# A change to a kernel

A Trainium2 kernel in raw Bass. Each change is traced through the code before it is run; then its result is given, and at the end why.

## The inputs

From the reference program:

~~~python
kernel_name = 'mk_cond_seq_d1_seqx_r2_3b6518'
_drawn_inputs = setup_inputs
def setup_inputs(seed: int=0):
    np.random.seed(seed)
    _w = jnp.asarray
    def _rec_inputs():
        import jax
        import jax.numpy as jnp
        _rk = jax.random.key(seed)
        x = -0.000125 + 0.9999 * jax.random.normal(jax.random.fold_in(_rk, 1), (4, 1024, 1024), jnp.float32)
        _lenS = 1024 - jax.random.randint(jax.random.fold_in(_rk, 7), (4,), 0, max(1, 1024 // 4) + 1, jnp.int32)
        _lenS2 = 1024 - jax.random.randint(jax.random.fold_in(_rk, 8), (4,), 0, max(1, 1024 // 4) + 1, jnp.int32)
        cond_2048 = 0.00782532 + 1.00527 * jax.random.normal(jax.random.fold_in(_rk, 11), (4, 1024), jnp.float32)
        return (x, cond_2048)
    x, cond_2048 = _rec_inputs()
    def _L0_cond_setup():
        import jax, jax.numpy as jnp
        import numpy as np
        B, T, LATENT, FFN, TEMB = (4, 2048, 128, 512, 1024)
        D = 8 * LATENT
        LN_EPS = 1e-05
        def _layernorm(h, g, b):
            mu = jnp.mean(h, axis=-1, keepdims=True)
            var = jnp.mean(jnp.square(h - mu), axis=-1, keepdims=True)
            return (h - mu) * jax.lax.rsqrt(var + LN_EPS) * g + b
        key = jax.random.key(seed)
        ks = jax.random.split(key, 12)
        s1 = 1.0 / np.sqrt(LATENT)
        s2 = 1.0 / np.sqrt(FFN)
        sd = 1.0 / np.sqrt(D)
        st = 1.0 / np.sqrt(TEMB)
        return {'x': jax.random.normal(ks[0], (B, T, D), dtype=jnp.float32), 'emb': jax.random.normal(ks[1], (B, TEMB), dtype=jnp.float32), 'W1': jax.random.uniform(ks[2], (8, LATENT, FFN), jnp.float32, -s1, s1), 'b1': jax.random.uniform(ks[3], (8, FFN), jnp.float32, -s1, s1), 'W2': jax.random.uniform(ks[4], (8, FFN, LATENT), jnp.float32, -s2, s2), 'b2': jax.random.uniform(ks[5], (8, LATENT), jnp.float32, -s2, s2), 'emb_W': jax.random.uniform(ks[6], (TEMB, 2 * D), jnp.float32, -st, st), 'emb_b': jax.random.uniform(ks[7], (2 * D,), jnp.float32, -st, st), 'ln_g': jnp.ones((D,), jnp.float32), 'ln_b': jnp.zeros((D,), jnp.float32), 'out_W': jax.random.uniform(ks[8], (D, D), jnp.float32, -sd, sd), 'out_b': jax.random.uniform(ks[9], (D,), jnp.float32, -sd, sd)}
    _L0_cond_all = _L0_cond_setup()
    _L0_cond_in = {k: v for k, v in _L0_cond_all.items() if k in ('W1', 'b1', 'W2', 'b2', 'emb_W', 'emb_b', 'ln_g', 'ln_b', 'out_W', 'out_b')}
    del _L0_cond_all
    return {'x': x, 'cond_2048': cond_2048, 'L0_cond_W1': _L0_cond_in['W1'], 'L0_cond_b1': _L0_cond_in['b1'], 'L0_cond_W2': _L0_cond_in['W2'], 'L0_cond_b2': _L0_cond_in['b2'], 'L0_cond_emb_W': _L0_cond_in['emb_W'], 'L0_cond_emb_b': _L0_cond_in['emb_b'], 'L0_cond_ln_g': _L0_cond_in['ln_g'], 'L0_cond_ln_b': _L0_cond_in['ln_b'], 'L0_cond_out_W': _L0_cond_in['out_W'], 'L0_cond_out_b': _L0_cond_in['out_b']}
def setup_inputs(seed=0):
    import zlib
    import numpy as np
    out = dict(_drawn_inputs(seed))
    spreads = {'L0_cond_ln_g': (1.0, 0.2), 'L0_cond_ln_b': (0.0, 0.1)}
    factors = {'L0_cond_emb_b': 6.371, 'L0_cond_out_b': 3.407}
    for name, (base, spread) in spreads.items():
        noise = np.random.default_rng([zlib.crc32(name.encode()), seed]).standard_normal(out[name].shape)
        drawn = base * np.exp(spread * noise) if base else spread * noise
        out[name] = jnp.asarray(drawn.astype(out[name].dtype))
    for name, factor in factors.items():
        out[name] = (out[name] * factor).astype(out[name].dtype)
    return out
~~~

## The kernel

This version passes the check below. Parts that the changes do not touch are left out, as marked.

~~~python
from contextlib import ExitStack
import concourse.bass as bass
from concourse import mybir
P = 128
F32 = mybir.dt.float32
F32R = mybir.dt.float32r
ALU = mybir.AluOpType
ACT = mybir.ActivationFunctionType
BANK = 512
LN_EPS = 1e-5
def cond_ffn_program(nc, x, xT, vectors, W1, W2, emb_W, out_W, out_b, out):
    B, T, D = x.shape
    G, L, FF = W1.shape
    C = FF // P
    KE = emb_W.shape[0] // P
    NE = emb_W.shape[1] // P
    TA = 2 * BANK
    NT = B * T // TA
    TP = 2 * P
    NP = B * T // TP
    PT = TA // TP
    QN = 2 * NP
    HG = G // 2
    assert L == P and D == G * L and T == TA and D == 2 * BANK and C == 4 and G == 8 and NT == 4
    LATE = range(HG, G)
    ORDER = [(g, t) for g in range(HG) for t in range(NT)] + [(g, t) for t in range(NT) for g in LATE]
    N = len(ORDER)
    M = N * C
    ITEM_OF = {it: n for n, it in enumerate(ORDER)}
    FIRST_ITEM = [min(ITEM_OF[g, t] for t in range(NT)) for g in range(G)]
    LAST_ITEM = [max(ITEM_OF[g, t] for t in range(NT)) for g in range(G)]
    Y0_ITEM = ITEM_OF[G - 1, 0]
    WS = 4
    LOADS = [("W", 0), ("W", 1), ("O", 0), ("W", 2), ("O", 1), ("O", 2), ("W", 3), ("O", 3), ("W", 4), ("O", 4),
             ("W", 5), ("O", 5), ("W", 6), ("O", 6), ("W", 7), ("O", 7)]
    SPLIT_ITEM = [None, 1, 2, 3, 5, 6, 7, 8, 9, 10, 11, 12, 13, 14, 16, 19]
    LOAD_OF = {u: j for j, u in enumerate(LOADS)}
    SPLIT_AT = {n: j for j, n in enumerate(SPLIT_ITEM) if n is not None}
    EMB_ITEM = [4 + 2 * r for r in range(KE)]
    TURN_ITEM = 20
    MEAN_ITEM = {23: 0, 25: 1}
    VAR_ITEM = {26: 0, 28: 1}
    MEAN_OF = {(p - 2, 0, 7): p for p in range(2, NP)}
    VAR_OF = {(p - 2, 1, 7): p for p in range(2, NP)}
    def act_rounds(m):
        return m % C in (3, 0)
    ROUNDED = [sum(act_rounds(q) == act_rounds(m) for q in range(m + 1)) for m in range(M)]
    y_scratch = nc.dram_tensor("y_scratch", [NP, P, G, TP], F32, kind="Internal").ap()
    R_B1 = 0
    R_B2 = R_B1 + G * C
    R_EB = R_B2 + G
    R_G = R_EB + NE
    R_B = R_G + G
    R_C = R_B + G
    ROWS = R_C + B * KE
    assert vectors.shape[1] == ROWS
    with ExitStack() as ctx:
        KB = 1024
        BASE = 33 * 512
        def at(name, shape, offset, dt=F32):
            return nc.alloc_sbuf_tensor_at(name, shape, dt, offset=BASE + offset)
        def sem(name):
            return ctx.enter_context(nc.semaphore(name))
        psum = ctx.enter_context(nc.psum_tensor("psum", [P, 8, BANK], F32))
        oW_hi = at("oW_hi", [P, G, D], 0, F32R)
        oW_lo = at("oW_lo", [P, G, D], 32 * KB, F32R)
        S0 = 64 * KB
        ident = at("ident", [P, P], S0)
        ones_r = at("ones_r", [P, P], S0 + 512, F32R)
        cols = at("cols", [P, ROWS], S0 + 1024)
        emb_rows = at("emb_rows", [P, BANK], S0 + 1536)
        cond_silu = at("cond_silu", [P, KE, 32], S0 + 3584)
        emb = at("emb", [P, NE, B], S0 + 4608)
# ... lines 74 to 84 left out
        rstd0 = at("rstd0", [P, TP], S0 + 1536)
        R0 = S0 + 10752
        emb_raw = at("emb_raw", [P, 2 * D], R0)
        wraw = at("wraw", [P, 2, 2 * FF], R0 + 8 * KB)
        W = at("W", [P, WS, 4, FF], R0 + 16 * KB, F32R)
        xT_raw = at("xT_raw", [P, 2, TA], R0 + 48 * KB)
        xT_hi = at("xT_hi", [P, 2, TA], R0 + 56 * KB, F32R)
        xT_lo = at("xT_lo", [P, 2, TA], R0 + 64 * KB, F32R)
        g_raw = at("g_raw", [P, 2, TA], R0 + 72 * KB)
        g_hi = at("g_hi", [P, 2, TA], R0 + 80 * KB, F32R)
        g_lo = at("g_lo", [P, 2, TA], R0 + 88 * KB, F32R)
        y_stage = at("y_stage", [P, 2, TA], R0 + 96 * KB)
        yb0 = at("yb0", [P, G, TP], R0)
        tanh0 = at("tanh0", [P, G, TP], R0 + 8 * KB)
        s_lo0 = at("s_lo0", [P, G, TP], R0 + 8 * KB, F32R)
        s_hi1 = at("s_hi1", [P, G, TP], R0 + 16 * KB, F32R)
        s_lo1 = at("s_lo1", [P, G, TP], R0 + 24 * KB, F32R)
        res = at("res", [P, 4, D], R0 + 48 * KB)
        yb2 = at("yb2", [P, G, TP], R0 + 64 * KB)
        yb1 = at("yb1", [P, G, TP], R0 + 104 * KB)
        sq = at("sq", [P, G, TP], R0 + 112 * KB)
        out_b_all = at("out_b_all", [P, D], R0 + 120 * KB)
        s_hi0 = at("s_hi0", [P, G, TP], R0 + 124 * KB, F32R)
        yb = (yb0, yb1, yb2)
        s_hi = (s_hi0, s_hi1)
        s_lo = (s_lo0, s_lo1)
        W1_HI, W1_LO, W2_HI, W2_LO = range(4)
        ident_zeroed = sem("ident_zeroed")
        ident_ready = sem("ident_ready")
        ones_set = sem("ones_set")
# ... lines 115 to 151 left out
        var_copied = sem("var_copied")
        std_done = sem("std_done")
        rstd_done = sem("rstd_done")
        normed = sem("normed")
        y0_halved = sem("y0_halved")
        y0_tanh = sem("y0_tanh")
        y0_silu = sem("y0_silu")
        silu_done = sem("silu_done")
        shi_done = sem("shi_done")
        slo_done = sem("slo_done")
        proj_done = sem("proj_done")
        out_b_landed = sem("out_b_landed")
        res_landed = [sem(f"res_landed{s}") for s in range(4)]
        res_biased = sem("res_biased")
        out_ready = sem("out_ready")
        out_stored = [sem(f"out_stored{s}") for s in range(4)]
        def pair(b):
            return psum[:, b:b + 2, :].rearrange("p b n -> p (b n)")
        def ring(m):
            return pair(2 * (m % 2))
        def y_psum(n):
            return pair(4 + 2 * (n % 2))
        def small(n):
            return psum[:, 4 + 2 * ((n + 1) % 2)]
        def proj(q):
            return pair(2 * (q % 2))
        mean_ps = psum[:, 4, 0:TP]
        rstd_ps = psum[:, 5, 0:TP]
        var_ps = psum[:, 7, 0:TP]
        def half_of(h):
            return slice(h * HG, (h + 1) * HG)
        oW_rows = out_W.rearrange("(g p) n -> g p n", p=P)
        emb_in = emb_W.rearrange("(r p) n -> r p n", p=P)
        x_rows = x.rearrange("b (s p) d -> (b s) p d", p=P)
        out_rows = out.rearrange("b (s p) d -> (b s) p d", p=P)
        block = ctx.enter_context(nc.Block())
        @block.sync
        def _(sp):
            def load_x(n):
                g, t = ORDER[n]
                sp.dma_start(xT_raw[:, n % 2], xT[t, g]).then_inc(x_landed[n % 2], 16)
            def load_raw(j):
                kind, g = LOADS[j]
                s = j % 2
                if kind == "W":
                    sp.dma_start(wraw[:, s, 0:FF], W1[g]).then_inc(wraw_landed[s], 16)
                    sp.dma_start(wraw[:, s, FF:2 * FF].rearrange("p (c l) -> p c l", c=C),
                                 W2[g].rearrange("(c p) l -> p c l", p=P)).then_inc(wraw_landed[s], 16)
                else:
                    for h in range(2):
                        half = slice(h * FF, (h + 1) * FF)
                        sp.dma_start(wraw[:, s, half], oW_rows[g, :, half]).then_inc(wraw_landed[s], 16)
            def load_emb(r):
                sp.dma_start(emb_raw[:], emb_in[r]).then_inc(emb_landed, 16)
            def load_y(p):
                sp.dma_start(yb[p % 3][:], y_scratch[p]).then_inc(y_landed[p % 3], 16)
            def load_res(q):
                sp.dma_start(res[:, q % 4], x_rows[q]).then_inc(res_landed[q % 4], 16)
            for h in range(2):
                part = slice(h * BANK, (h + 1) * BANK)
                sp.dma_start(xT_raw[:, 0, part], xT[0, 0, :, part]).then_inc(x0_landed[h], 16)
            sp.dma_start(cols[:], vectors).then_inc(vec_landed, 16)
            load_x(1)
            load_raw(1)
            load_emb(0)
            for n in range(N):
                if n + 2 < N:
                    sp.wait_ge(xlo_done, n + 1)
                    load_x(n + 2)
                j = 0 if n == 0 else SPLIT_AT.get(n - 1)
                if j == 0:
                    sp.wait_ge(w_split, 2)
                    load_raw(2)
                if n - 1 in SPLIT_AT and SPLIT_AT[n - 1] + 2 < len(LOADS):
                    sp.wait_ge(w_split, 2 * (SPLIT_AT[n - 1] + 1))
                    load_raw(SPLIT_AT[n - 1] + 2)
                if n - 1 in EMB_ITEM[:-1]:
                    r = EMB_ITEM.index(n - 1) + 1
                    sp.wait_ge(emb_chunk, r)
                    load_emb(r)
                if n == Y0_ITEM + 1:
                    sp.dma_start(out_b_all[:], out_b.rearrange("(o d) -> o d", o=1).to_broadcast([P, D])
                                 ).then_inc(out_b_landed, 16)
                    sp.wait_ge(emb_chunk, KE)
                    for s in range(2):
                        sp.wait_ge(y_stored[s], 16 * len(range(s, Y0_ITEM + 1, 2)))
                    for p in range(2):
                        load_y(p)
                if n == N - 1:
                    sp.wait_ge(slo_done, 2)
                    load_y(3)
                    sp.wait_ge(s1_done, M)
                    load_y(2)
                    for q in range(2):
                        load_res(q)
                sp.wait_ge(y_staged, n + 1)
                g, t = ORDER[n]
                sp.dma_start(y_scratch[PT * t:PT * t + PT, :, g].rearrange("h p t -> p h t"),
                             y_stage[:, n % 2].rearrange("p (h t) -> p h t", h=PT)).then_inc(y_stored[n % 2], 16)
            for q in range(2, 4):
                load_res(q)
            for s in range(2):
                sp.wait_ge(y_stored[s], 16 * (N // 2))
            for q in range(QN):
                if q < QN - 1:
                    sp.wait_ge(out_ready, q + 1)
                    sp.dma_start(out_rows[q], res[:, q % 4]).then_inc(out_stored[q % 4], 16)
                else:
                    for h in range(2):
                        half = slice(h * BANK, (h + 1) * BANK)
                        sp.wait_ge(out_ready, QN + h)
                        sp.dma_start(out_rows[q, :, half], res[:, q % 4, half]).then_inc(out_stored[q % 4], 16)
                if q % 2 == 0 and q // 2 + 4 < NP:
                    p = q // 2 + 4
                    sp.wait_ge(slo_done, 2 * (p - 3) + 2)
                    load_y(p)
                if q >= 1 and q + 3 < QN:
                    sp.wait_ge(out_stored[(q - 1) % 4], 16 * ((q - 1) // 4 + 1))
                    load_res(q + 3)
            for s in range(4):
                sp.wait_ge(out_stored[s], 16 * (QN // 4 + (s == (QN - 1) % 4)))
        @block.gpsimd
        def _(pool):
            nc.gpsimd.memset(ident[:], 0.0).then_inc(ident_zeroed, 1)
            pool.wait_ge(ident_zeroed, 1)
            nc.gpsimd.affine_select(out=ident[:], in_=ident[:], compare_op=ALU.not_equal, fill=1.0,
                                    base=0, pattern=[[-1, P]], channel_multiplier=1).then_inc(ident_ready, 1)
            pool.wait_ge(out_b_landed, 16)
            for q in range(QN):
                if q == 0:
                    pool.wait_ge(rstd_done, 2)
                else:
                    pool.wait_ge(proj_done, q)
                pool.wait_ge(res_landed[q % 4], 16 * (q // 4 + 1))
                nc.gpsimd.tensor_tensor(res[:, q % 4], res[:, q % 4], out_b_all[:], ALU.add).then_inc(res_biased, 1)
        @block.scalar
        def _(act):
            act.dma_start(wraw[:, 0, 0:FF], W1[0]).then_inc(w1_landed, 16)
            act.dma_start(wraw[:, 0, FF:2 * FF].rearrange("p (c l) -> p c l", c=C),
                          W2[0].rearrange("(c p) l -> p c l", p=P)).then_inc(w2_landed, 16)
            nc.scalar.preload_act_table(ACT.Silu)
            def round_x(n):
                act.wait_ge(x_landed[n % 2], 16 * ((n + n % 2) // 2))
                nc.scalar.copy(xT_hi[:, n % 2], xT_raw[:, n % 2]).then_inc(xhi_done, 1)
            def gelu(m):
                n, c = divmod(m, C)
                act.wait_ge(s1_done, m + 1)
                if m >= 2:
                    act.wait_ge(glo_done, m - 1)
                k = ORDER[n][0] * C + c
                nc.scalar.activation(g_raw[:, m % 2], ring(m), ACT.Gelu,
                                     bias=cols[:, R_B1 + k:R_B1 + k + 1]).then_inc(gelu_done, 1)
                if act_rounds(m):
                    act.wait_ge(gelu_done, m + 1)
                    if m >= 2:
                        act.wait_ge(s2_done, m - 1)
                    nc.scalar.copy(g_hi[:, m % 2], g_raw[:, m % 2]).then_inc(ghi_act, 1)
            def stage_y(n):
                g = ORDER[n][0]
                act.wait_ge(s2_done, C * n + C)
                if n >= 2:
                    act.wait_ge(y_stored[n % 2], 16 * (n // 2))
                nc.scalar.activation(y_stage[:, n % 2], y_psum(n), ACT.Identity,
                                     bias=cols[:, R_B2 + g:R_B2 + g + 1]).then_inc(y_staged, 1)
            def square(p, h):
                act.wait_ge(centred, 2 * p + h + 1)
                if p == 1:
                    act.wait_ge(var_tree, 3)
                nc.scalar.activation(sq[:, half_of(h)], yb[p % 3][:, half_of(h)], ACT.Square).then_inc(squared, 1)
            def round_s(p, h):
                if p >= 2:
                    act.wait_ge(proj_done, 2 * p - 2)
                nc.scalar.copy(s_hi[p % 2][:, half_of(h)], yb[p % 3][:, half_of(h)]).then_inc(shi_done, 1)
            def root(p, var):
                nc.scalar.preload_act_table(ACT.Sqrt)
                if p < 2:
                    act.wait_ge(var_copied, p + 1)
                act.wait_ge(var_done, p + 1)
                if p >= 1:
                    act.wait_ge(rstd_done, p)
                nc.scalar.activation(std[:], var, ACT.Sqrt, bias=eps[:]).then_inc(std_done, 1)
            def tanh_y0(h):
                act.wait_ge(y0_halved, (h + 1) * HG)
                nc.scalar.activation(tanh0[:, half_of(h)], yb0[:, half_of(h)], ACT.Tanh).then_inc(y0_tanh, 1)
            def round_y0(h):
                act.wait_ge(y0_silu, h + 1)
                round_s(0, h)
            for h in range(2):
                part = slice(h * BANK, (h + 1) * BANK)
                act.wait_ge(x0_landed[h], 16)
                nc.scalar.copy(xT_hi[:, 0, part], xT_raw[:, 0, part]).then_inc(xhi_done if h else x0_hi, 1)
            act.wait_ge(vec_landed, 16)
            act.wait_ge(cond_zeroed, 1)
            nc.scalar.activation(cond_silu[:, :, 0:B], cols[:, R_C:R_C + B * KE].rearrange("p (b k) -> p k b", b=B),
                                 ACT.Silu).then_inc(silu_cond_done, 1)
# ... lines 347 to 349 left out
            for m in range(M):
                n, c = divmod(m, C)
                if m == 0:
                    round_x(1)
                if c == 2 and n + 2 < N:
                    round_x(n + 2)
                if (n, c) == (27, 0):
# ... lines 357 to 371 left out
                    tanh_y0(1)
                if (n, c) == (30, 1):
                    round_y0(0)
                if (n, c) == (30, 2):
                    round_y0(1)
                if c == C - 1 and n < N - 1:
                    stage_y(n)
            root(1, total1[:])
            nc.scalar.preload_act_table(ACT.Silu)
            stage_y(N - 1)
            for i in range(NP - 1):
                p = i + 1
                for h in range(2):
                    act.wait_ge(normed, 2 * p + h + 1)
                    for g in range(h * HG, (h + 1) * HG):
                        b = p // PT
                        nc.scalar.activation(yb[p % 3][:, g], yb[p % 3][:, g], ACT.Silu, scale=mod_a[:, b, g:g + 1],
                                             bias=mod_c[:, b, g:g + 1]).then_inc(silu_done, 1)
                    act.wait_ge(silu_done, G * i + (h + 1) * HG)
                    round_s(p, h)
                if p + 1 < NP:
                    square(p + 1, 0)
                    square(p + 1, 1)
                    root(p + 1, var_ps)
                    nc.scalar.preload_act_table(ACT.Silu)
        @block.vector
        def _(dve):
            nc.vector.memset(emb_rows[:], 0.0).then_inc(emb_copied, 1)
            nc.vector.memset(cond_silu[:], 0.0).then_inc(cond_zeroed, 1)
            nc.vector.memset(std[:, 0:P], 1.0 / D).then_inc(ones_set, 1)
            nc.vector.memset(eps[:], LN_EPS).then_inc(ones_set, 1)
            dve.wait_ge(ones_set, 2)
            nc.vector.tensor_copy(ones_r[:], std[:, 0:P]).then_inc(ones_ready, 1)
            def split_raw(j, h):
                kind, g = LOADS[j]
                half = slice(h * FF, (h + 1) * FF)
                if kind == "W":
                    hi, lo = W[:, g % WS, 2 * h], W[:, g % WS, 2 * h + 1]
                    if g >= WS:
                        dve.wait_ge(s2_done, C * (LAST_ITEM[g - WS] + 1))
                else:
                    hi, lo = oW_hi[:, g, half], oW_lo[:, g, half]
                if j == 0:
                    dve.wait_ge(w2_landed if h else w1_landed, 16)
                else:
                    dve.wait_ge(wraw_landed[j % 2], 32 * sum(q % 2 == j % 2 for q in range(1, j + 1)))
                raw = wraw[:, j % 2, half]
                nc.vector.tensor_copy(hi, raw).then_inc(w_rounded, 1)
                dve.wait_ge(w_rounded, 2 * j + h + 1)
                nc.vector.tensor_tensor(lo, raw, hi.bitcast(F32), ALU.subtract).then_inc(w_split, 1)
            split_raw(0, 0)
            for h in range(2):
                part = slice(h * BANK, (h + 1) * BANK)
                dve.wait_ge(xhi_done if h else x0_hi, 1)
                nc.vector.tensor_tensor(xT_lo[:, 0, part], xT_raw[:, 0, part], xT_hi[:, 0, part].bitcast(F32),
                                        ALU.subtract).then_inc(xlo_done if h else x0_lo, 1)
            split_raw(0, 1)
            def rest_x(n):
                dve.wait_ge(xhi_done, n + 1)
                nc.vector.tensor_tensor(xT_lo[:, n % 2], xT_raw[:, n % 2], xT_hi[:, n % 2].bitcast(F32),
                                        ALU.subtract).then_inc(xlo_done, 1)
            def split_gelu(m):
                if act_rounds(m):
                    dve.wait_ge(ghi_act, ROUNDED[m])
                else:
                    dve.wait_ge(gelu_done, m + 1)
                    if m >= 2:
                        dve.wait_ge(s2_done, m - 1)
                    nc.vector.tensor_copy(g_hi[:, m % 2], g_raw[:, m % 2]).then_inc(ghi_dve, 1)
                    dve.wait_ge(ghi_dve, ROUNDED[m])
                nc.vector.tensor_tensor(g_lo[:, m % 2], g_raw[:, m % 2], g_hi[:, m % 2].bitcast(F32),
                                        ALU.subtract).then_inc(glo_done, 1)
            def modulation():
                dve.wait_ge(emb_copied, KE + 2)
                nc.vector.tensor_tensor(emb[:], emb[:], cols[:, R_EB:R_EB + NE].unsqueeze(2).to_broadcast([P, NE, B]),
                                        ALU.add).then_inc(mod_step, 1)
                dve.wait_ge(mod_step, 1)
                scale = emb[:, 0:G].rearrange("p g b -> p b g")
                shift = emb[:, G:NE].rearrange("p g b -> p b g")
                g_all = cols[:, R_G:R_G + G].unsqueeze(1).to_broadcast([P, B, G])
                b_all = cols[:, R_B:R_B + G].unsqueeze(1).to_broadcast([P, B, G])
                nc.vector.tensor_scalar(mod_t[:], scale, 1.0, None, ALU.add).then_inc(mod_step, 1)
                dve.wait_ge(mod_step, 2)
                nc.vector.tensor_tensor(mod_a[:], mod_t[:], g_all, ALU.mult).then_inc(mod_step, 1)
                nc.vector.tensor_tensor(mod_c[:], mod_t[:], b_all, ALU.mult).then_inc(mod_step, 1)
                dve.wait_ge(mod_step, 4)
                nc.vector.tensor_tensor(mod_c[:], mod_c[:], shift, ALU.add).then_inc(mod_step, 1)
                dve.wait_ge(mod_step, 5)
                nc.vector.tensor_scalar(half_a[:], mod_a[:, 0], 0.5, None, ALU.mult).then_inc(mod_step, 1)
                nc.vector.tensor_scalar(half_c[:], mod_c[:, 0], 0.5, None, ALU.mult).then_inc(mod_step, 1)
            def mean_sum_first(p):
                dve.wait_ge(y_landed[p % 3], 16 * (p // 3 + 1))
                nc.vector.tensor_tensor(sq[:, 0:4], yb[p % 3][:, 0:4], yb[p % 3][:, 4:8], ALU.add
                                        ).then_inc(mean_tree, 1)
            def total_of(p):
                return (total1 if p == 1 else total)[:]
            def mean_sum_rest(p):
                dve.wait_ge(mean_tree, 3 * p + 1)
                nc.vector.tensor_tensor(sq[:, 0:2], sq[:, 0:2], sq[:, 2:4], ALU.add).then_inc(mean_tree, 1)
                dve.wait_ge(mean_tree, 3 * p + 2)
                nc.vector.tensor_tensor(total_of(p), sq[:, 0], sq[:, 1], ALU.add).then_inc(mean_tree, 1)
            def mean_split_up(p):
                dve.wait_ge(mean_tree, 3 * p + 3)
                nc.vector.tensor_copy(sum_hi[:], total_of(p)).then_inc(mean_split, 1)
                dve.wait_ge(mean_split, 2 * p + 1)
                nc.vector.tensor_tensor(sum_lo[:], total_of(p), sum_hi[:].bitcast(F32), ALU.subtract
                                        ).then_inc(mean_split, 1)
            def centre(p, h, mean):
                dve.wait_ge(mean_done, p + 1)
                part = yb[p % 3][:, half_of(h)]
                nc.vector.tensor_tensor(part, part, mean.unsqueeze(1).to_broadcast([P, HG, TP]), ALU.subtract
                                        ).then_inc(centred, 1)
            def var_sum_first(p):
                dve.wait_ge(squared, 2 * p + 2)
                nc.vector.tensor_tensor(sq[:, 0:4], sq[:, 0:4], sq[:, 4:8], ALU.add).then_inc(var_tree, 1)
            def var_sum_rest(p):
                dve.wait_ge(var_tree, 3 * p + 1)
                nc.vector.tensor_tensor(sq[:, 0:2], sq[:, 0:2], sq[:, 2:4], ALU.add).then_inc(var_tree, 1)
                dve.wait_ge(var_tree, 3 * p + 2)
                nc.vector.tensor_tensor(total_of(p), sq[:, 0], sq[:, 1], ALU.add).then_inc(var_tree, 1)
            def var_split_up(p):
                dve.wait_ge(var_tree, 3 * p + 3)
                nc.vector.tensor_copy(sum_hi[:], total_of(p)).then_inc(var_split, 1)
                dve.wait_ge(var_split, 2 * p + 1)
                nc.vector.tensor_tensor(sum_lo[:], total_of(p), sum_hi[:].bitcast(F32), ALU.subtract
                                        ).then_inc(var_split, 1)
            def copy_var(p, var):
                dve.wait_ge(var_done, p + 1)
                nc.vector.tensor_copy(total_of(p), var).then_inc(var_copied, 1)
            def invert(p, rstd):
                dve.wait_ge(std_done, p + 1)
                nc.vector.reciprocal(rstd, std[:]).then_inc(rstd_done, 1)
            def norm(p, h, rstd):
                dve.wait_ge(rstd_done, p + 1)
                part = yb[p % 3][:, half_of(h)]
                nc.vector.tensor_tensor(part, part, rstd.unsqueeze(1).to_broadcast([P, HG, TP]), ALU.mult
                                        ).then_inc(normed, 1)
            def halve_y0(h):
                for g in range(h * HG, (h + 1) * HG):
                    dve.wait_ge(mod_step, 7)
                    dve.wait_ge(normed, h + 1)
                    nc.vector.tensor_scalar(yb0[:, g], yb0[:, g], half_a[:, g:g + 1], half_c[:, g:g + 1],
                                            ALU.mult, ALU.add).then_inc(y0_halved, 1)
            def silu_y0(h):
                dve.wait_ge(y0_tanh, h + 1)
                part = yb0[:, half_of(h)]
                nc.vector.scalar_tensor_tensor(part, tanh0[:, half_of(h)], 1.0, part, ALU.add, ALU.mult
                                               ).then_inc(y0_silu, 1)
            def rest_s(p, h):
                dve.wait_ge(shi_done, 2 * p + h + 1)
                nc.vector.tensor_tensor(s_lo[p % 2][:, half_of(h)], yb[p % 3][:, half_of(h)],
                                        s_hi[p % 2][:, half_of(h)].bitcast(F32), ALU.subtract).then_inc(slo_done, 1)
            dve.wait_ge(vec_landed, 16)
            split_gelu(0)
            split_gelu(1)
            for m in range(M):
                n, c = divmod(m, C)
                if m == 0:
                    rest_x(1)
                if c == 3 and n + 2 < N:
                    rest_x(n + 2)
                if m + 2 < M:
                    split_gelu(m + 2)
                if c in (0, 1) and n in SPLIT_AT:
                    split_raw(SPLIT_AT[n], c)
                if c == 2 and n in EMB_ITEM:
                    r = EMB_ITEM.index(n)
                    dve.wait_ge(emb_chunk, r + 1)
                    dve.wait_ge(emb_copied, r + 1)
                    nc.vector.tensor_tensor(emb_rows[:], small(n), emb_rows[:], ALU.add).then_inc(emb_copied, 1)
                if (n, c) == (TURN_ITEM, 2):
                    dve.wait_ge(emb_turned, 1)
# ... lines 544 to 587 left out
                if (n, c) == (28, 2):
                    norm(0, 1, rstd0[:])
                if (n, c) == (29, 0):
                    halve_y0(1)
                if (n, c) == (29, 2):
                    silu_y0(0)
                if (n, c) == (30, 1):
                    silu_y0(1)
                if (n, c) == (30, 2):
                    rest_s(0, 0)
                if (n, c) == (31, 0):
                    rest_s(0, 1)
            def finish(q):
                dve.wait_ge(proj_done, q + 1)
                dve.wait_ge(res_biased, q + 1)
                nc.vector.tensor_tensor(res[:, q % 4], proj(q), res[:, q % 4], ALU.add).then_inc(out_ready, 1)
            for i in range(NP):
                p, ahead = i + 1, i + 2
                if i > 0:
                    finish(2 * i - 1)
                if p < NP:
                    invert(p, rstd_ps)
                    norm(p, 0, rstd_ps)
                    norm(p, 1, rstd_ps)
                if ahead < NP:
                    mean_sum_first(ahead)
                    mean_sum_rest(ahead)
                    mean_split_up(ahead)
                if p < NP:
                    rest_s(p, 0)
                finish(2 * i)
                if ahead < NP:
                    centre(ahead, 0, mean_ps)
                    centre(ahead, 1, mean_ps)
                if p < NP:
                    rest_s(p, 1)
                if ahead < NP:
                    var_sum_first(ahead)
                    var_sum_rest(ahead)
                    var_split_up(ahead)
            dve.wait_ge(res_biased, QN)
            for h in range(2):
                half = slice(h * BANK, (h + 1) * BANK)
                dve.wait_ge(proj_done, QN + h)
                nc.vector.tensor_tensor(res[:, (QN - 1) % 4, half], proj(QN - 1)[:, half], res[:, (QN - 1) % 4, half],
                                        ALU.add).then_inc(out_ready, 1)
        @block.tensor
        def _(pe):
            def first(m, low_part=None):
                n, c = divmod(m, C)
                g = ORDER[n][0]
                cut = slice(c * P, (c + 1) * P)
                if m >= 2:
                    pe.wait_ge(gelu_done, m - 1)
                for k, (w, v) in enumerate(((W1_HI, xT_hi), (W1_LO, xT_hi), (W1_HI, xT_lo))):
                    if k == 2 and low_part is not None:
                        pe.wait_ge(xlo_done, low_part)
                    for h in range(2):
                        half = slice(h * BANK, (h + 1) * BANK)
                        mm = nc.tensor.matmul(ring(m)[:, half], W[:, g % WS, w, cut], v[:, n % 2, half],
                                              start=(k == 0), stop=(k == 2))
                mm.then_inc(s1_done, 1)
            def second(m):
                n, c = divmod(m, C)
                g = ORDER[n][0]
                cut = slice(c * P, (c + 1) * P)
                if c == 0 and n >= 2:
                    pe.wait_ge(y_staged, n - 1)
                pe.wait_ge(ghi_act if act_rounds(m) else ghi_dve, ROUNDED[m])
                for k, (w, v) in enumerate(((W2_HI, g_hi), (W2_LO, g_hi), (W2_HI, g_lo))):
                    if k == 2:
                        pe.wait_ge(glo_done, m + 1)
                    for h in range(2):
                        half = slice(h * BANK, (h + 1) * BANK)
                        mm = nc.tensor.matmul(y_psum(n)[:, half], W[:, g % WS, w, cut], v[:, m % 2, half],
                                              start=(c == 0 and k == 0), stop=(c == C - 1 and k == 2))
                mm.then_inc(s2_done, 1)
            def embed(r, n):
                pe.wait_ge(y_staged, n)
                pe.wait_ge(emb_landed, 16 * (r + 1))
                for j in range(4):
                    mm = nc.tensor.matmul(small(n)[32 * j:32 * j + 32], cond_silu[:, r],
                                          emb_raw[:, j * BANK:(j + 1) * BANK],
                                          start=True, stop=True, tile_position=(0, 32 * j))
                mm.then_inc(emb_chunk, 1)
            def turn(n):
                pe.wait_ge(y_staged, n)
                pe.wait_ge(ident_ready, 1)
                pe.wait_ge(emb_copied, KE + 1)
                for j in range(4):
                    mm = nc.tensor.transpose(small(n)[:, j * P:(j + 1) * P], emb_rows[:, j * P:(j + 1) * P], ident[:])
                mm.then_inc(emb_turned, 1)
            def row_sum(ps):
                nc.tensor.matmul(ps, ones_r[:], sum_hi[:], start=True, stop=False)
                return nc.tensor.matmul(ps, ones_r[:], sum_lo[:], start=False, stop=True)
            def mean_of(p, ps):
                pe.wait_ge(mean_split, 2 * p + 2)
                row_sum(ps).then_inc(mean_done, 1)
            def var_of(p, ps):
                pe.wait_ge(var_split, 2 * p + 2)
                row_sum(ps).then_inc(var_done, 1)
# ... lines 689 to 692 left out
            for h in range(2):
                half = slice(h * BANK, (h + 1) * BANK)
                for k, (w, v) in enumerate(((W1_HI, xT_hi), (W1_LO, xT_hi), (W1_HI, xT_lo))):
                    if k == 0:
                        pe.wait_ge(xhi_done if h else x0_hi, 1)
                    if k == 2:
                        pe.wait_ge(xlo_done if h else x0_lo, 1)
                    mm = nc.tensor.matmul(ring(0)[:, half], W[:, 0, w, 0:P], v[:, 0, half],
                                          start=(k == 0), stop=(k == 2))
            mm.then_inc(s1_done, 1)
            first(1)
            pe.wait_ge(w_split, 2)
            for m in range(M):
                n, c = divmod(m, C)
                if c == 2 and n in EMB_ITEM:
                    if n == EMB_ITEM[0]:
                        pe.wait_ge(silu_cond_done, 1)
                    embed(EMB_ITEM.index(n), n)
                if (n, c) == (TURN_ITEM, 2):
                    turn(n)
                if c == 1 and n in MEAN_ITEM:
                    pe.wait_ge(y_staged, n)
                    pe.wait_ge(ones_ready, 1)
                    mean_of(MEAN_ITEM[n], small(n)[:, 0:TP])
                if c == 1 and n in VAR_ITEM:
                    pe.wait_ge(y_staged, n)
                    var_of(VAR_ITEM[n], small(n)[:, 0:TP])
                if m + 2 < M:
                    if c == 2:
                        pe.wait_ge(xhi_done, n + 2)
                        g = ORDER[n + 1][0]
                        if FIRST_ITEM[g] == n + 1:
                            pe.wait_ge(w_split, 2 * (LOAD_OF["W", g] + 1))
                    first(m + 2, n + 2 if c == 2 else None)
                if c == 0:
                    if n - 1 in EMB_ITEM:
# ... lines 729 to 736 left out
            def project(q, g):
                s = q // 2 % 2
                cut = slice(q % 2 * P, (q % 2 + 1) * P)
                for k, (v, w) in enumerate(((s_hi[s], oW_hi), (s_hi[s], oW_lo), (s_lo[s], oW_hi))):
                    for h in range(2):
                        half = slice(h * BANK, (h + 1) * BANK)
                        mm = nc.tensor.matmul(proj(q)[:, half], v[:, g, cut], w[:, g, half],
                                              start=(g == 0 and k == 0), stop=(g == G - 1 and k == 2))
                if g == G - 1:
                    mm.then_inc(proj_done, 1)
            def project_halves(q):
                s = q // 2 % 2
                cut = slice(q % 2 * P, (q % 2 + 1) * P)
                for h in range(2):
                    half = slice(h * BANK, (h + 1) * BANK)
                    for g in range(G):
                        for k, (v, w) in enumerate(((s_hi[s], oW_hi), (s_hi[s], oW_lo), (s_lo[s], oW_hi))):
                            mm = nc.tensor.matmul(proj(q)[:, half], v[:, g, cut], w[:, g, half],
                                                  start=(g == 0 and k == 0), stop=(g == G - 1 and k == 2))
                    mm.then_inc(proj_done, 1)
            for i in range(NP):
                for t in range(2):
                    q = 2 * i + t
                    if q >= 2:
                        pe.wait_ge(out_ready, q - 1)
                    else:
                        pe.wait_ge(gelu_done, M - 1 + q)
# ... lines 764 to 766 left out
                    for g in range(G):
                        if t == 0 and g % HG == 0:
                            pe.wait_ge(slo_done, 2 * i + g // HG + 1)
                        project(q, g)
                        if (i, t, g) in MEAN_OF:
# ... lines 772 to 776 left out
def kernel(**inputs):
# ... lines 778 to 782 left out
    B, T, D = x.shape
# ... lines 784 to 797 left out
    for name, v in ins.items():
        a = _np.ascontiguousarray(v)
        arrays[f"in_{name}"] = a
        args.append(nc.dram_tensor(f"in_{name}", a.shape, _mybir.dt.from_np(a.dtype), kind="ExternalInput").ap())
    args.append(nc.dram_tensor("out", (B, T, D), F32, kind="ExternalOutput").ap())
# ... lines 803 to 806 left out
~~~

## The check

Each version is built for the chip and then run in the instruction-level simulator with its race detector on. The run must end, and the outputs must be finite and agree with the reference within bounds. A version can fail by a data race, a semaphore race, a deadlock, NaN or inf, wrong values, a read of memory that it has not written, or a refusal by the build. The simulator fills memory that was never written with NaN and refuses most reads of bytes that still belong to an earlier tile. The race detector takes semaphore waits and drains, with what follows from them, as order. Queue order serves between TensorE's matmuls and transposes, except in the row-tile case below; on another engine it does not order a compute instruction's write after an earlier compute instruction's read, whatever the distance. It also counts as data races, when nothing orders them, two engines on one PSUM bank and 32-partition quadrant, reads included; two matmuls from different row tiles of one tiling mode into one bank and quadrant; and two Pool instructions in which different Q7 cores both read or both write the same 16 partitions, the cores being counted from each operand's start partition. A wait on an engine's compute instruction covers its earlier compute instructions. Most reads of SBUF or PSUM bytes last written under another tensor's name are refused, padding included.

## Change 1, to the kernel above

~~~diff
--- before.py
+++ after.py
@@ -99,7 +99,7 @@
         s_lo0 = at("s_lo0", [P, G, TP], R0 + 8 * KB, F32R)
         s_hi1 = at("s_hi1", [P, G, TP], R0 + 16 * KB, F32R)
         s_lo1 = at("s_lo1", [P, G, TP], R0 + 24 * KB, F32R)
-        res = at("res", [P, 4, D], R0 + 48 * KB)
+        tile_out = at("tile_out", [P, 4, D], R0 + 48 * KB)
         yb2 = at("yb2", [P, G, TP], R0 + 64 * KB)
         yb1 = at("yb1", [P, G, TP], R0 + 104 * KB)
         sq = at("sq", [P, G, TP], R0 + 112 * KB)
@@ -161,10 +161,10 @@
         slo_done = sem("slo_done")
         proj_done = sem("proj_done")
         out_b_landed = sem("out_b_landed")
-        res_landed = [sem(f"res_landed{s}") for s in range(4)]
-        res_biased = sem("res_biased")
+        x_placed = [sem(f"x_placed{s}") for s in range(4)]
+        bias_added = [sem(f"bias_added{s}") for s in range(4)]
         out_ready = sem("out_ready")
-        out_stored = [sem(f"out_stored{s}") for s in range(4)]
+        out_added = [sem(f"out_added{s}") for s in range(4)]
         def pair(b):
             return psum[:, b:b + 2, :].rearrange("p b n -> p (b n)")
         def ring(m):
@@ -205,8 +205,8 @@
                 sp.dma_start(emb_raw[:], emb_in[r]).then_inc(emb_landed, 16)
             def load_y(p):
                 sp.dma_start(yb[p % 3][:], y_scratch[p]).then_inc(y_landed[p % 3], 16)
-            def load_res(q):
-                sp.dma_start(res[:, q % 4], x_rows[q]).then_inc(res_landed[q % 4], 16)
+            def place_x(q):
+                sp.dma_start(out_rows[q], x_rows[q]).then_inc(x_placed[q % 4], 16)
             for h in range(2):
                 part = slice(h * BANK, (h + 1) * BANK)
                 sp.dma_start(xT_raw[:, 0, part], xT[0, 0, :, part]).then_inc(x0_landed[h], 16)
@@ -229,9 +229,10 @@
                     r = EMB_ITEM.index(n - 1) + 1
                     sp.wait_ge(emb_chunk, r)
                     load_emb(r)
-                if n == Y0_ITEM + 1:
+                if n == 2:
                     sp.dma_start(out_b_all[:], out_b.rearrange("(o d) -> o d", o=1).to_broadcast([P, D])
                                  ).then_inc(out_b_landed, 16)
+                if n == Y0_ITEM + 1:
                     sp.wait_ge(emb_chunk, KE)
                     for s in range(2):
                         sp.wait_ge(y_stored[s], 16 * len(range(s, Y0_ITEM + 1, 2)))
@@ -242,34 +243,16 @@
                     load_y(3)
                     sp.wait_ge(s1_done, M)
                     load_y(2)
-                    for q in range(2):
-                        load_res(q)
                 sp.wait_ge(y_staged, n + 1)
                 g, t = ORDER[n]
                 sp.dma_start(y_scratch[PT * t:PT * t + PT, :, g].rearrange("h p t -> p h t"),
                              y_stage[:, n % 2].rearrange("p (h t) -> p h t", h=PT)).then_inc(y_stored[n % 2], 16)
-            for q in range(2, 4):
-                load_res(q)
+                place_x(n)
             for s in range(2):
                 sp.wait_ge(y_stored[s], 16 * (N // 2))
-            for q in range(QN):
-                if q < QN - 1:
-                    sp.wait_ge(out_ready, q + 1)
-                    sp.dma_start(out_rows[q], res[:, q % 4]).then_inc(out_stored[q % 4], 16)
-                else:
-                    for h in range(2):
-                        half = slice(h * BANK, (h + 1) * BANK)
-                        sp.wait_ge(out_ready, QN + h)
-                        sp.dma_start(out_rows[q, :, half], res[:, q % 4, half]).then_inc(out_stored[q % 4], 16)
-                if q % 2 == 0 and q // 2 + 4 < NP:
-                    p = q // 2 + 4
-                    sp.wait_ge(slo_done, 2 * (p - 3) + 2)
-                    load_y(p)
-                if q >= 1 and q + 3 < QN:
-                    sp.wait_ge(out_stored[(q - 1) % 4], 16 * ((q - 1) // 4 + 1))
-                    load_res(q + 3)
-            for s in range(4):
-                sp.wait_ge(out_stored[s], 16 * (QN // 4 + (s == (QN - 1) % 4)))
+            for p in range(4, NP):
+                sp.wait_ge(slo_done, 2 * (p - 3) + 2)
+                load_y(p)
         @block.gpsimd
         def _(pool):
             nc.gpsimd.memset(ident[:], 0.0).then_inc(ident_zeroed, 1)
@@ -278,12 +261,20 @@
                                     base=0, pattern=[[-1, P]], channel_multiplier=1).then_inc(ident_ready, 1)
             pool.wait_ge(out_b_landed, 16)
             for q in range(QN):
-                if q == 0:
-                    pool.wait_ge(rstd_done, 2)
-                else:
-                    pool.wait_ge(proj_done, q)
-                pool.wait_ge(res_landed[q % 4], 16 * (q // 4 + 1))
-                nc.gpsimd.tensor_tensor(res[:, q % 4], res[:, q % 4], out_b_all[:], ALU.add).then_inc(res_biased, 1)
+                pool.wait_ge(x_placed[q % 4], 16 * (q // 4 + 1))
+                pool.dma_start(out_rows[q], out_b_all[:], accum_op=ALU.add).then_inc(bias_added[q % 4], 16)
+            for q in range(QN - 1):
+                pool.wait_ge(bias_added[q % 4], 16 * (q // 4 + 1))
+                pool.wait_ge(out_ready, q + 1)
+                pool.dma_start(out_rows[q], tile_out[:, q % 4], accum_op=ALU.add).then_inc(out_added[q % 4], 16)
+            pool.wait_ge(bias_added[(QN - 1) % 4], 16 * (QN // 4))
+            for h in range(2):
+                half = slice(h * BANK, (h + 1) * BANK)
+                pool.wait_ge(out_ready, QN + h)
+                pool.dma_start(out_rows[QN - 1, :, half], tile_out[:, (QN - 1) % 4, half], accum_op=ALU.add
+                               ).then_inc(out_added[(QN - 1) % 4], 16)
+            for s in range(4):
+                pool.wait_ge(out_added[s], 16 * (QN // 4 + (s == (QN - 1) % 4)))
         @block.scalar
         def _(act):
             act.dma_start(wraw[:, 0, 0:FF], W1[0]).then_inc(w1_landed, 16)
@@ -330,6 +321,11 @@
                 if p >= 1:
                     act.wait_ge(rstd_done, p)
                 nc.scalar.activation(std[:], var, ACT.Sqrt, bias=eps[:]).then_inc(std_done, 1)
+            def take_out(q):
+                act.wait_ge(proj_done, q + 1)
+                if q >= 4:
+                    act.wait_ge(out_added[q % 4], 16 * (q // 4))
+                nc.scalar.copy(tile_out[:, q % 4], proj(q)).then_inc(out_ready, 1)
             def tanh_y0(h):
                 act.wait_ge(y0_halved, (h + 1) * HG)
                 nc.scalar.activation(tanh0[:, half_of(h)], yb0[:, half_of(h)], ACT.Tanh).then_inc(y0_tanh, 1)
@@ -381,6 +377,8 @@
             stage_y(N - 1)
             for i in range(NP - 1):
                 p = i + 1
+                if i > 0:
+                    take_out(2 * i - 1)
                 for h in range(2):
                     act.wait_ge(normed, 2 * p + h + 1)
                     for g in range(h * HG, (h + 1) * HG):
@@ -389,11 +387,19 @@
                                              bias=mod_c[:, b, g:g + 1]).then_inc(silu_done, 1)
                     act.wait_ge(silu_done, G * i + (h + 1) * HG)
                     round_s(p, h)
+                take_out(2 * i)
                 if p + 1 < NP:
                     square(p + 1, 0)
                     square(p + 1, 1)
                     root(p + 1, var_ps)
                     nc.scalar.preload_act_table(ACT.Silu)
+            take_out(QN - 3)
+            take_out(QN - 2)
+            act.wait_ge(out_added[(QN - 1) % 4], 16 * (QN // 4 - 1))
+            for h in range(2):
+                half = slice(h * BANK, (h + 1) * BANK)
+                act.wait_ge(proj_done, QN + h)
+                nc.scalar.copy(tile_out[:, (QN - 1) % 4, half], proj(QN - 1)[:, half]).then_inc(out_ready, 1)
         @block.vector
         def _(dve):
             nc.vector.memset(emb_rows[:], 0.0).then_inc(emb_copied, 1)
@@ -597,14 +603,8 @@
                     rest_s(0, 0)
                 if (n, c) == (31, 0):
                     rest_s(0, 1)
-            def finish(q):
-                dve.wait_ge(proj_done, q + 1)
-                dve.wait_ge(res_biased, q + 1)
-                nc.vector.tensor_tensor(res[:, q % 4], proj(q), res[:, q % 4], ALU.add).then_inc(out_ready, 1)
             for i in range(NP):
                 p, ahead = i + 1, i + 2
-                if i > 0:
-                    finish(2 * i - 1)
                 if p < NP:
                     invert(p, rstd_ps)
                     norm(p, 0, rstd_ps)
@@ -615,7 +615,6 @@
                     mean_split_up(ahead)
                 if p < NP:
                     rest_s(p, 0)
-                finish(2 * i)
                 if ahead < NP:
                     centre(ahead, 0, mean_ps)
                     centre(ahead, 1, mean_ps)
@@ -625,12 +624,6 @@
                     var_sum_first(ahead)
                     var_sum_rest(ahead)
                     var_split_up(ahead)
-            dve.wait_ge(res_biased, QN)
-            for h in range(2):
-                half = slice(h * BANK, (h + 1) * BANK)
-                dve.wait_ge(proj_done, QN + h)
-                nc.vector.tensor_tensor(res[:, (QN - 1) % 4, half], proj(QN - 1)[:, half], res[:, (QN - 1) % 4, half],
-                                        ALU.add).then_inc(out_ready, 1)
         @block.tensor
         def _(pe):
             def first(m, low_part=None):
~~~

### Trace

1. The diff in order.
 - `res` becomes `tile_out`: same shape, 16 KiB per partition at R0 + 48 KB.
 - `res_landed`, `res_biased` and `out_stored` become `x_placed[4]`, `bias_added[4]` and `out_added[4]`.
 - `load_res` becomes `place_x(q)`, a DRAM-to-DRAM copy of `x_rows[q]` into `out_rows[q]`.
 - The load of `out_b_all` moves to n == 2.
 - SP's tail keeps only `load_y(4..15)`; `place_x(n)` runs once per item.
 - Pool issues accumulating DMAs: 32 of bias, then 31 of tiles, then two halves.
 - ACT gains `take_out`, copying `proj(q)` to `tile_out`.
 - DVE loses `finish` and the last halves.

2. Sizes. B*T = 4096, TP = 256, so NP = 16 and QN = 32. NT = 4 and G = 8 give N = 32. `place_x(n)` for n = 0..31 therefore covers each of the 32 row tiles once. Each `x_placed[s]` and `bias_added[s]` takes eight DMAs, total 128. The counts fit.

3. Does `tile_out` land on live bytes? R0 + 48..64 KB is `xT_raw` and `xT_hi`. The first writer is `take_out(0)`, after `act.wait_ge(proj_done, q + 1)`. PE's matmuls on `xT_hi` come before project in its order. DVE's reads of `xT_raw` end in `xlo_done`, which PE takes in `first(m + 2, n + 2 ...)`. Both are covered by `proj_done`. `yb2` begins at 64 KB. ACT writes all of a slot before Pool's DMA reads it under the same name, after `out_ready`.

4. Does the early load of `out_b_all` collide? It takes R0 + 120..124 KB, between `sq` (112..120) and `s_hi0` (from 124). No printed buffer shares it. Lines 74 to 84 are left out, so nothing is concluded about them.

5. PSUM under `take_out`. `proj(q)` is banks 0-1 or 2-3. PE's project(q) waits `out_ready >= q - 1`, which is the copy of tile q-2 in the same pair. `mean_ps`, `rstd_ps` and `var_ps` sit in banks 4, 5 and 7, so no copy meets them. ScalarE may read PSUM and write SBUF.

6. Could the new ACT order deadlock? At i = 1, p = 2: `take_out(1)` needs project(1); then `normed` for p = 2 needs `std_done` from root(2), issued in the i = 0 trip. `round_s(2, h)` needs `proj_done >= 2`, also project(1). `take_out(2)` needs project(2), whose s parts come from p = 1. `root(3)` needs var_of(3), at project(3), which needs `out_ready >= 2`, already given by `take_out(1)`. The last trip, i = 14, does 27 and 28; then 29, 30 and the halves of 31 follow. No cycle among these.

7. Which waits leave with `finish` on DVE? Its `proj_done` waits. `rest_s(p, h)` overwrites `s_lo[p % 2]`, read by PE at p-2; it waits on `shi_done`, and ACT's `round_s` has waited `proj_done, 2 * p - 2`. That still orders it. `sum_hi` is overwritten in `var_split_up` after `centre` waited `mean_done`, and in the next `mean_split_up` after `invert`, hence after `var_done`. Those stay ordered.

8. Are the DMAs legal? The Trainium skill's DMA page ties accumulate to the GpSimd queue, which is used here, and all data is fp32. The same page warns that an accumulate reads and later writes its destination, so earlier writes of the bytes must be waited for. That puts the weight on the `x_placed` and `bias_added` counts.

9. `x_placed`. Pool's first trip is `pool.wait_ge(x_placed[q % 4], 16 * (q // 4 + 1))`: q = 0 waits slot 0 >= 16. SP issues place_x(0) at n = 0 and place_x(4) at n = 4, both adding to slot 0. What holds place_x(4) until place_x(0) has completed? SP's waits between are `xlo_done`, `w_split`, `emb_chunk` and `y_staged`. `y_staged` leads to `y_stored` through `stage_y`. No printed line waits on `x_placed` outside Pool, and nothing on SP waits on `bias_added`. So no wait on `x_placed` itself holds place_x(4) back, and the suspicion is that the 16 can be made partly of the later one's increments.

10. Does the shared SP queue close that? The skill's DMA page says completion is not FIFO per issuing engine, and that two in-flight DMAs on one semaphore can meet a wait before the earlier has landed. The old code held this rule: `load_res(q + 3)` came after `out_stored`, and `load_x(n + 2)` comes after `xlo_done`. The suspicion stands.

11. `bias_added` is plainer still. The first Pool loop issues all 32 bias DMAs, each waiting only for `x_placed`. DMAs 0, 4, ..., 28 all add to slot 0. Only afterwards does `pool.wait_ge(bias_added[q % 4], 16 * (q // 4 + 1))` run: q = 0 waits >= 16 when up to 128 may arrive; a middle trip, q = 16, waits 80 of 128. Any of the eight DMAs can supply those increments. Only q = 28..31 wait for the full 128.

12. `out_added`. DMA q is issued after `out_ready >= q + 1`; `take_out(q)` for q >= 4 first waits `out_added[q % 4] >= 16 * (q // 4)`, so DMA q-4 is complete. The two halves of tile 31 share slot 3, but the only later wait is for 144, the whole sum. This semaphore is sound.

13. Ranking. Step 11 leaves waits that increments of different unordered DMAs can meet, on every schedule, by structure; step 9 leaves a suspicion. Pool's wait on `x_placed[0]` comes first. If it is ambiguous, the consequence would be an accumulate unordered with the copy into the same `out_rows`, a data race that follows from the wait. Space, PSUM, operands and progress check out on the printed lines. The forecast is a semaphore race; what is less sure is whether the detector names the resulting DRAM overlap instead.

Verdict before the run: it fails with a semaphore race (chance of passing: 9 in 100).

### Result

The version failed with a semaphore race.

~~~text
SemaphoreRace: Pool (I-421) waits for semaphore $162 bias_added0 >= 16, which can be met by Pool (I-357) (incremented it to 16) and also by Pool (I-413) (incremented it to 128): on hardware the wait may pass after either.
~~~

## Trying a fix

Step 11 found this: I-357 is bias DMA 0, I-413 bias DMA 28, and the wait for 16 on `bias_added0` is the second loop's q = 0. Each slot's DMAs must complete in turn. Step 9's `x_placed` is under the same suspicion, so both issuing loops get the wait.

~~~diff
--- before.py
+++ after.py
@@ -207,4 +207,6 @@
                 sp.dma_start(yb[p % 3][:], y_scratch[p]).then_inc(y_landed[p % 3], 16)
             def place_x(q):
+                if q >= 4:
+                    sp.wait_ge(x_placed[q % 4], 16 * (q // 4))
                 sp.dma_start(out_rows[q], x_rows[q]).then_inc(x_placed[q % 4], 16)
             for h in range(2):
@@ -263,4 +265,6 @@
             for q in range(QN):
                 pool.wait_ge(x_placed[q % 4], 16 * (q // 4 + 1))
+                if q >= 4:
+                    pool.wait_ge(bias_added[q % 4], 16 * (q // 4))
                 pool.dma_start(out_rows[q], out_b_all[:], accum_op=ALU.add).then_inc(bias_added[q % 4], 16)
             for q in range(QN - 1):
~~~

DMA q is now issued only after DMA q-4 of its slot has completed, so increments beyond a waited count follow the counted ones; bias DMA 28 waits for 112. The same holds for `x_placed`. The new waits need only DMAs already issued, and SP never waits for Pool, so no cycle appears. What remains is a fault hidden behind the first, in the left-out lines or in the accumulates on `out_rows`. Chance of passing: 86 in 100.

The patched version passed the check.

The run confirms that the check passes with both new waits, but it was not run on a chip, and no run tested the `x_placed` hunk alone. The patch cures the fault: two bias DMAs of one slot no longer overlap. "Each slot's DMAs must complete in turn" is too strong: waiting for the full 128 per slot would also serve. "SP never waits for Pool" holds only directly: its `slo_done` waits depend on ACT, which waits for `out_added`.

## Why change 1 failed

The rule: a wait for part of a semaphore's total is sound when each increment that it does not count is ordered after the wait, or after the increments that it counts. Before the change, the bias was a Pool `tensor_tensor` adding 1 to `res_biased`, not a DMA whose 16 increments arrive separately.

The Trainium skill's DMA page gives the ground: those 16 come from engines finishing independently. It also says that a write landing inside an accumulate is lost, so a chip could lose a bias or a tile addition in a row of `out`; not run.

The trace in hindsight. The forecast was right, and step 11 decided it.

Step 9 is false in "SP's waits between are `xlo_done`, `w_split`, `emb_chunk` and `y_staged`": `EMB_ITEM` starts at 4, so the first `emb_chunk` wait falls at n = 5, after place_x(4).

Step 13's "comes first" for Pool's wait on `x_placed[0]` holds in program order but not as a forecast of the report: the message names `bias_added0`. No message shows an `x_placed` fault.

Step 7 names too little: with `finish` and the last halves, DVE loses its `res_biased` waits as well as its `proj_done` waits. Two steps are too broad. None of the three changes the verdict. In step 1, SP's tail keeps its two `y_stored` waits besides the `load_y` calls. In step 3, "ACT writes all of a slot before Pool's DMA reads it" fails for tile 31, where each half is stored after its own copy alone.

Step 4 met left-out lines 74 to 84 and said so.

To carry over. When several DMAs share a semaphore, check for each wait for less than the total that every increment it does not count is ordered after the wait, or after the increments that it counts. If not, hold the later DMAs back until one of these holds, or wait for the total.
